# A change to a kernel

A Trainium2 kernel in raw Bass. Each change is traced through the code before it is run; then its result is given, and at the end why.

## The inputs

From the reference program:

~~~python
kernel_name = 'mk_vit_tower_d1_tok_img256_r4_a9f777'
~~~

The reference program's inputs, by name, type and shape:

~~~text
x: float32 [16, 1, 128, 512]
L0_tok_W: float32 [64, 64]
L0_tok_b: float32 [64]
L0_tok_pos_embed: float32 [1, 1024, 64]
L0_attn_kln_weight: float32 [8, 1, 8]
L0_attn_kln_bias: float32 [8, 1, 8]
L0_attn_vln_weight: float32 [8, 1, 8]
L0_attn_vln_bias: float32 [8, 1, 8]
L0_ffn_gate_w: float32 [64, 16]
L0_ffn_gate_b: float32 [16]
L0_ffn_w1: float32 [16, 64, 128]
L0_ffn_b1: float32 [16, 128]
L0_ffn_w2: float32 [16, 128, 64]
L0_ffn_b2: float32 [16, 64]
L0_ffn_gamma: float32 [64]
L0_ffn_beta: float32 [64]
~~~

## The kernel

This version passes the check below. Parts that the changes do not touch are left out, as marked.

~~~python
from contextlib import ExitStack
import concourse.bass as bass
from concourse import mybir
F32 = mybir.dt.float32
U32 = mybir.dt.uint32
ALU = mybir.AluOpType
ACT = mybir.ActivationFunctionType
AX_X = mybir.AxisListType.X
P = 128
B = 16
N = 1024
T = N // P
C = 64
HEADS = 8
HD = C // HEADS
GROUPS = T * HEADS
NE = 16
FH = 128
UN = P // NE
CHUNKS = FH // UN
W = 512
TILES = N // W
TT = W // P
STEP = CHUNKS * TILES
BANKS = 7
GRING = STEP
RRING = 4
EPS = 1e-5
# ... lines 29 to 34 stand in the diff
    return g // TURN * len(POOL_SLOTS) + sum(x <= g % TURN for x in POOL_SLOTS)
def dve_gated(g):
    return g + 1 - pool_gated(g)
def has(batch):
    return 0 <= batch < B
def tower(nc, patches, tok_w, pos, vectors, kv_weight, kv_bias, per_row, w1, w2, b2, fixed, gates_turned,
          tokens_mem, x_mem, y_mem, embed_mem, out):
    with ExitStack() as ctx:
        def sb(name, shape, dt=F32):
            return ctx.enter_context(nc.sbuf_tensor(name, shape, dt))
        def sem(name):
            return ctx.enter_context(nc.semaphore(name))
        fixed_sb = sb("fixed_sb", [P, 2 * P + NE + T + 1])
        eye = fixed_sb[:, 0:P]
# ... lines 49 to 60 left out
        kaug = kvaug[:, 0:2 * C]
        vaug = kvaug[:, 2 * C:3 * C]
        kwv = sb("kwv", [C, 2])
        gw2 = sb("gw2", [P, 2 * NE])
# ... lines 65 to 77 stand in the diff
        b2x = sb("b2x", [P, C])
        b2y = sb("b2y", [P, C])
        one8 = sb("one8", [P, T])
        epsc = sb("epsc", [P, 1])
        warm = sb("warm", [P, 1])
        xin = [sb(f"xin{i}", [P, W]) for i in range(2)]
# ... lines 84 to 121 left out
        xs = [sb(f"xs{i}", [P, W]) for i in range(2)]
# ... lines 123 to 129 left out
        wt1 = sb("wt1", [P, T])
        wt2 = sb("wt2", [P, T])
        hit1 = sb("hit1", [P, T * NE])
        hit2 = sb("hit2", [P, T * NE])
        gat1 = sb("gat1", [P, T * NE])
# ... lines 135 to 141 stand in the diff
        yt = sb("yt", [P, W])
        yc = sb("yc", [P, T * C])
        sq3 = sb("sq3", [P, T * C])
# ... lines 145 to 157 left out
        ps = [ctx.enter_context(nc.psum_tensor(f"ps{i}", [P, W], F32)) for i in range(BANKS)]
        py = ctx.enter_context(nc.psum_tensor("py", [P, W], F32))
        pos_in, embed_in, ffn_in = sem("pos_in"), sem("embed_in"), sem("ffn_in")
# ... lines 161 to 169 stand in the diff
            sem(x) for x in ("embedded", "h_ready", "sums_ready", "hmean_ready", "mean1_ready"))
        sum1_ready, hc_ready, sq1_ready, hss_ready, sqt_ready, ss1_ready, std1_ready, hstd_ready = (
            sem(x) for x in ("sum1_ready", "hc_ready", "sq1_ready", "hss_ready", "sqt_ready",
                             "ss1_ready", "std1_ready", "hstd_ready"))
        rstd1_ready, den_ready, rden_ready, n_ready, hcen_ready = (
            sem(x) for x in ("rstd1_ready", "den_ready", "rden_ready", "n_ready", "hcen_ready"))
        ht_turned, ht_copied = sem("ht_turned"), sem("ht_copied")
        m_done, m_copied, t_done, t_copied, kv_done, am0_ready, am_ready = (
            sem(x) for x in ("m_done", "m_copied", "t_done", "t_copied", "kv_done", "am0_ready",
                             "am_ready"))
        attended, osc_ready, h2_ready, halves_ready, stats_ready = (
            sem(x) for x in ("attended", "osc_ready", "h2_ready", "halves_ready", "stats_ready"))
        std2_ready, nmean2_ready, rstd2_ready, shift2_ready, xn_ready, hb_ready = (
            sem(x) for x in ("std2_ready", "nmean2_ready", "rstd2_ready", "shift2_ready", "xn_ready",
                             "hb_ready"))
        x_turned, xs_ready = sem("x_turned"), sem("xs_ready")
        biased_ready = sem("biased_ready")
        logits_done, logit_ready, top_ready, topi_ready, topf_ready, gap_ready, egap_ready = (
            sem(x) for x in ("logits_done", "logit_ready", "top_ready", "topi_ready", "topf_ready",
                             "gap_ready", "egap_ready"))
# ... lines 190 to 196 stand in the diff
        gated_dve, gated_pool = sem("gated_dve"), sem("gated_pool")
        y_pairs = sem("y_pairs")
        x0_ready = sem("x0_ready")
        e32_ready, e_out, e_in = sem("e32_ready"), sem("e_out"), sem("e_in")
        ht32_ready, x32_ready, y32_ready = (sem(x) for x in ("ht32_ready", "x32_ready", "y32_ready"))
        ht_out, x_out, y_out, ht_in, x_in, f_in = (
            sem(x) for x in ("ht_out", "x_out", "y_out", "ht_in", "x_in", "f_in"))
        yc_ready, ss3_ready, std3_ready = (sem(x) for x in ("yc_ready", "ss3_ready", "std3_ready"))
        rstd3_ready, yn_ready, yg_ready, res_ready = (
            sem(x) for x in ("rstd3_ready", "yn_ready", "yg_ready", "res_ready"))
        y_half, end_copied, end_turned, end_y_ready, end_sq_ready, end_ss_ready = (
            sem(x) for x in ("y_half", "end_copied", "end_turned", "end_y_ready", "end_sq_ready", "end_ss_ready"))
        end_std_ready, end_rstd_ready, end_yg_ready, end_res_ready = (
            sem(x) for x in ("end_std_ready", "end_rstd_ready", "end_yg_ready", "end_res_ready"))
        def half_of(half):
            return slice(half * W // 2, (half + 1) * W // 2)
        def blocks_of(half):
            return range(half * TT, (half + 1) * TT)
        def wait(eng, s, value):
            if value > 0:
                eng.wait_ge(s, value)
        def pairs(buf):
            return buf[:, :].rearrange("p (j q) -> p j q", q=P)
        def gates_of(par, tile, first=0, last=TT):
# ... lines 221 to 227 left out
        def block_of(t):
            return slice(t * C, (t + 1) * C)
        def heads(buf):
            return buf[:, :].rearrange("p (g d) -> p g d", d=HD)
        def per_block(small, n=C):
            return small[:, :].unsqueeze(2).to_broadcast([P, T, n])
# ... lines 234 to 242 left out
        def _(sp):
# ... lines 244 to 251 left out
            def gates_to_memory(k):
                sp.wait_ge(gates32_ready, k)
                wait(sp, gates_in, UN * 16 * (k - 1))
                sp.dma_start(gates_turned[:, :], gates32[:, :]).then_inc(gates_out, 16)
            def gates_from_memory(k, par):
                sp.wait_ge(gates_out, 16 * k)
                wait(sp, y_pairs, CHUNKS * (k - 1))
# ... lines 259 to 310 left out
            sp.dma_start(kvaug[C:C + 1, :], kv_bias.unsqueeze(0)).then_inc(embed_in, 16)
            sp.dma_start(b1s[:, :], per_row[:, NE:NE + CHUNKS]).then_inc(b1_in, 16)
# ... lines 313 to 316 left out
            sp.dma_start(w2f[:, :], w2[:, :]).then_inc(w2_in, 16)
# ... lines 318 to 350 left out
        def _(pool):
            nc.gpsimd.memset(b2f[:, :], 0.0).then_inc(zero_ready, 1)
# ... lines 353 to 357 left out
            pool.dma_start(b2f[0:NE, :], b2[:, :]).then_inc(b2_in, 16)
            def center_tokens(k):
# ... lines 360 to 365 left out
                nc.gpsimd.tensor_tensor(blocks(hcen), blocks(h[k % 3]), per_block(nmean1),
                                        ALU.add).then_inc(hcen_ready, 1)
            def add_attention(k):
# ... lines 369 to 371 left out
                nc.gpsimd.tensor_tensor(h2[:, :], osc[:, :], h[k % 3][:, :], ALU.add).then_inc(h2_ready, 1)
# ... lines 373 to 376 left out
            def gate_sum(k):
                pool.wait_ge(egap_ready, k + 1)
                wait(pool, wt1_ready, k)
                nc.gpsimd.tensor_tensor(gden[:, :], egap[:, :], one8[:, :], ALU.add).then_inc(gden_ready, 1)
            def experts(buf):
                return buf[:, :].rearrange("p (t e) -> p t e", e=NE)
            def weigh_experts(k):
# ... lines 384 to 405 stand in the diff
                wait(pool, xn_ready, k)
                nc.gpsimd.tensor_tensor(shift2[:, :], nmean2[:, :], rstd2[:, :],
                                        ALU.mult).then_inc(shift2_ready, 1)
            def add_beta(k):
                pool.wait_ge(h2_ready, k + 1)
                wait(pool, res_ready, k - 3)
                nc.gpsimd.tensor_tensor(blocks(hb[k % 4]), blocks(h2), over_blocks(bet),
                                        ALU.add).then_inc(hb_ready, 1)
            def times_gamma(k):
                pool.wait_ge(yn_ready, k + 1)
                wait(pool, res_ready, k)
                nc.gpsimd.tensor_tensor(blocks(yg), blocks(yn), over_blocks(gam),
                                        ALU.mult).then_inc(yg_ready, 1)
            def add_residual(k):
                pool.wait_ge(yg_ready, k + 1)
                wait(pool, stored, 16 * k)
                nc.gpsimd.tensor_tensor(res[:, :], yg[:, :], hb[k % 4][:, :], ALU.add).then_inc(res_ready, 1)
            def gate_chunk(s, par, q):
                g = STEP * s + q
                n = pool_gated(g)
# ... lines 426 to 429 left out
                else:
                    pool.wait_ge(gates_in, UN * 16 * s)
                nc.gpsimd.tensor_tensor(pairs(hg[g % GRING]), pairs(rl[n % RRING]), gates_of(par, q % TILES),
                                        ALU.mult).then_inc(gated_pool, 1)
            def bias_products():
                pool.wait_ge(w2_in, 16)
                pool.wait_ge(b1_in, 16)
                nc.gpsimd.tensor_tensor(wb[:, :].rearrange("p (n c) -> p n c", c=C),
# ... lines 438 to 462 stand in the diff
                    exp_gap(s + 1)
                    gate_sum(s + 1)
# ... lines 465 to 470 stand in the diff
                    times_gamma(s - 1)
                    add_residual(s - 1)
                if has(s + 2):
                    shift_again(s + 2)
            pipeline(step)
        @block.scalar
        def _(act):
            act.dma_start(wt[:, :], tok_w[:, :]).then_inc(wt_in, 16)
            act.dma_start(vectors_sb[:, :], vectors.unsqueeze(0).to_broadcast([P, 3 * C + NE])).then_inc(pos_in, 16)
# ... lines 480 to 482 left out
            def square_heads(k):
                act.wait_ge(hc_ready, k + 1)
# ... lines 485 to 490 left out
            def roots(k):
# ... lines 492 to 494 left out
                nc.scalar.activation(std1[:, :], ss1[:, :], ACT.Sqrt, bias=epsc[:, 0:1],
                                     scale=1.0 / C).then_inc(std1_ready, 1)
                act.wait_ge(hss_ready, k + 1)
                nc.scalar.activation(hstd[:, :], hss[:, :], ACT.Sqrt,
                                     scale=1.0 / (HD - 1)).then_inc(hstd_ready, 1)
            def copy_ht(k):
                act.wait_ge(ht_turned, k + 1)
                wait(act, attended, k)
                nc.scalar.activation(ht[:, :], ps[1][:, :], ACT.Copy).then_inc(ht_copied, 1)
            def copy_m(k):
                act.wait_ge(m_done, k + 1)
                nc.scalar.activation(maug[:, :], ps[5][0:C + 1, 0:C + 1], ACT.Copy).then_inc(m_copied, 1)
            def copy_t(k):
                act.wait_ge(t_done, k + 1)
                nc.scalar.activation(tm[:, :], ps[5][0:C + 1, 0:C], ACT.Copy).then_inc(t_copied, 1)
            def root_again(k):
                act.wait_ge(stats_ready, k + 1)
                wait(act, rstd2_ready, k)
                wait(act, shift2_ready, k)
                nc.scalar.activation(std2[:, :], stats2[:, :, 1], ACT.Sqrt,
                                     bias=epsc[:, 0:1]).then_inc(std2_ready, 1)
                nc.scalar.activation(nmean2[:, :], stats2[:, :, 0], ACT.Copy,
                                     scale=-1.0).then_inc(nmean2_ready, 1)
            def normalise_again(k):
                act.wait_ge(shift2_ready, k + 1)
                wait(act, yc_ready, k - 2)
                if k <= 4:
                    wait(act, x_turned, k - 2)
                else:
                    act.wait_ge(x32_ready, k - 4)
                for t in range(T // 2 if k == 0 else 0, T):
                    last = nc.scalar.activation(xn[k % 3][:, block_of(t)], h2[:, block_of(t)], ACT.Identity,
                                                bias=shift2[:, t:t + 1], scale=rstd2[:, t:t + 1])
                last.then_inc(xn_ready, 1)
# ... lines 529 to 540 stand in the diff
                nc.scalar.activation(gates_of(par, half), pairs(ps[3 + half]), ACT.Copy).then_inc(g_copied, 1)
            def add_gate_bias_rows(k):
                act.wait_ge(logits_done, k + 1)
                nc.scalar.activation(ps[4][:, P:2 * P], ps[4][:, 0:P], ACT.Identity,
                                     bias=gbias_rows).then_inc(biased_ready, 1)
            def square_last(k):
                act.wait_ge(yc_ready, k + 1)
                for t in range(T):
                    last = nc.scalar.activation(sq3[:, block_of(t)], yc[:, block_of(t)], ACT.Square,
                                                accum_out=ss3[:, t:t + 1])
                last.then_inc(ss3_ready, 1)
            def root_last(k):
                act.wait_ge(ss3_ready, k + 1)
                wait(act, rstd3_ready, k)
                nc.scalar.activation(std3[:, :], ss3[:, :], ACT.Sqrt, bias=epsc[:, 0:1],
                                     scale=1.0 / C).then_inc(std3_ready, 1)
            def scale_last(k):
                act.wait_ge(rstd3_ready, k + 1)
                wait(act, yg_ready, k)
                for t in range(T):
                    last = nc.scalar.activation(yn[:, block_of(t)], yc[:, block_of(t)], ACT.Copy,
                                                scale=rstd3[:, t:t + 1])
                last.then_inc(yn_ready, 1)
            def relu(s, q):
                g = STEP * s + q
                n = pool_gated(g)
                c = q // TILES
                act.wait_ge(s_done, g + 1)
                wait(act, gated_pool, n - RRING)
                nc.scalar.activation(rl[n % RRING][:, :], ps[bank_of(g)][:, :], ACT.Relu,
                                     bias=b1s[:, c:c + 1]).then_inc(relu_done, 1)
# ... lines 572 to 580 stand in the diff
            square_heads(0)
            square_tokens(0)
# ... lines 583 to 592 stand in the diff
            square_heads(2)
            root_again(0)
            normalise_again(0)
            copy_m(1)
# ... lines 597 to 616 stand in the diff
                    add_gate_bias_rows(s + 1)
                if has(s - 1):
                    square_last(s - 1)
# ... lines 620 to 624 left out
                if has(s + 2):
                    root_again(s + 2)
                if has(s + 3):
                    roots(s + 3)
                if has(s + 2):
                    normalise_again(s + 2)
# ... lines 631 to 635 left out
            for half in range(2):
                act.wait_ge(y_half, half + 1)
                nc.scalar.activation(yt[:, half_of(half)], (py, ps[2])[half][:, 0:W // 2],
                                     ACT.Copy).then_inc(end_copied, 1)
# ... lines 640 to 643 left out
                nc.scalar.activation(end_std[:, half * TT:(half + 1) * TT], end_ss[:, half * TT:(half + 1) * TT],
                                     ACT.Sqrt, bias=epsc[:, 0:1], scale=1.0 / C).then_inc(end_std_ready, 1)
        @block.vector
        def _(dve):
            dve.wait_ge(pos_in, 2 * 16)
            nc.vector.tensor_tensor(blocks(posb), blocks(posb), over_blocks(tokb),
                                    ALU.add).then_inc(pos_ready, 1)
            dve.wait_ge(pos_ready, 1)
            def kv_diagonals():
                dve.wait_ge(embed_in, 3 * 16)
                nc.vector.tensor_scalar(kaug[0:C, :].rearrange("p (n c) -> p n c", n=2),
                                        eye[0:C, 0:C].unsqueeze(1).to_broadcast([C, 2, C]), kwv[:, 0:1],
                                        None, ALU.mult).then_inc(kv_weights, 1)
                nc.vector.tensor_scalar(vaug[0:C, :], eye[0:C, 0:C], kwv[:, 1:2], None,
                                        ALU.mult).then_inc(kv_weights, 1)
            def add_position(k, bank=6):
                dve.wait_ge(embedded, k + 1)
                wait(dve, h2_ready, k - 2)
                nc.vector.tensor_tensor(h[k % 3][:, :], ps[bank][:, :], posb[:, :], ALU.add).then_inc(h_ready, 1)
            def add_position_from_memory(k):
                dve.wait_ge(e_in, 16 * (k - 3))
                wait(dve, h2_ready, k - 2)
                nc.vector.tensor_tensor(h[k % 3][:, :], emb[:, :], posb[:, :], ALU.add).then_inc(h_ready, 1)
            def head_sums(k):
                dve.wait_ge(h_ready, k + 1)
                nc.vector.tensor_reduce(hsum[:, :], heads(h[k % 3]), AX_X, ALU.add).then_inc(sums_ready, 1)
            def token_sums(k):
                dve.wait_ge(sums_ready, k + 1)
                nc.vector.tensor_reduce(sum1[:, :], hsum[:, :].rearrange("p (t g) -> p t g", g=HEADS),
                                        AX_X, ALU.add).then_inc(sum1_ready, 1)
                nc.vector.tensor_scalar(hmean[:, :], hsum[:, :], 1.0 / HD, None,
                                        ALU.mult).then_inc(hmean_ready, 1)
            def token_mean(k):
                dve.wait_ge(sum1_ready, k + 1)
                wait(dve, hcen_ready, k)
                nc.vector.tensor_scalar(nmean1[:, :], sum1[:, :], -1.0 / C, None,
                                        ALU.mult).then_inc(mean1_ready, 1)
            def center_heads(k):
                dve.wait_ge(hmean_ready, k + 1)
                nc.vector.tensor_tensor(heads(hc[k % 2]), heads(h[k % 3]), per_head(hmean),
                                        ALU.subtract).then_inc(hc_ready, 1)
            def head_squares(k):
                dve.wait_ge(sq1_ready, k + 1)
                wait(dve, hstd_ready, k)
                nc.vector.tensor_reduce(hss[:, :], heads(sq1), AX_X, ALU.add).then_inc(hss_ready, 1)
            def token_squares(k):
                dve.wait_ge(sqt_ready, k + 1)
                wait(dve, std1_ready, k)
                nc.vector.tensor_reduce(ss1[:, :], blocks(sqt), AX_X, ALU.add).then_inc(ss1_ready, 1)
# ... lines 693 to 697 left out
            def head_denominators(k):
                dve.wait_ge(std1_ready, k + 1)
                dve.wait_ge(hstd_ready, k + 1)
                nc.vector.scalar_tensor_tensor(groups(den), per_block(std1, HEADS), EPS, groups(hstd),
                                               ALU.mult, ALU.add).then_inc(den_ready, 1)
# ... lines 703 to 705 left out
            def normalise_heads(k):
                dve.wait_ge(rden_ready, k + 1)
                wait(dve, m_done, k)
                nc.vector.tensor_tensor(
# ... lines 710 to 712 left out
                    .to_broadcast([P, T, HEADS, HD]), ALU.mult).then_inc(n_ready, 1)
            def attention_matrix(k):
                dve.wait_ge(kv_done, k + 1)
                nc.vector.tensor_tensor(am0[:, :].rearrange("p (n c) -> p n c", n=2),
                                        ps[5][:, 0:C].unsqueeze(1).to_broadcast([P, 2, C]),
                                        mask_n[:, :].rearrange("p (n c) -> p n c", n=2),
                                        ALU.mult).then_inc(am0_ready, 1)
            def add_identity(k):
                dve.wait_ge(am0_ready, k + 1)
                wait(dve, attended, k)
                nc.vector.tensor_tensor(am[:, :], am0[:, :], eye[:, :], ALU.add).then_inc(am_ready, 1)
            def scale_attention(k, par):
                dve.wait_ge(attended, k + 1)
                wait(dve, h2_ready, k)
                nc.vector.tensor_tensor(blocks(osc), blocks(ps[6]), per_block(rstd1[par]),
                                        ALU.mult).then_inc(osc_ready, 1)
            def statistics(k, half):
                if half == 0:
                    dve.wait_ge(h2_ready, k + 1)
                for t in range(half * TT, half * TT + TT):
                    last = nc.vector.bn_stats(halves[:, t, :], h2[:, t * C:(t + 1) * C])
                last.then_inc(halves_ready, 1)
            def aggregate(k):
                dve.wait_ge(halves_ready, 2 * k + 2)
                wait(dve, nmean2_ready, k)
                wait(dve, std2_ready, k)
                for t in range(T):
                    last = nc.vector.bn_aggr(stats2[:, t, :], halves[:, t, :])
                last.then_inc(stats_ready, 1)
            def scale_again(k):
                dve.wait_ge(std2_ready, k + 1)
                wait(dve, xn_ready, k)
                nc.vector.reciprocal(rstd2[:, :], std2[:, :]).then_inc(rstd2_ready, 1)
# ... lines 746 to 751 left out
            def experts(buf):
                return buf[:, :].rearrange("p (t e) -> p t e", e=NE)
            def add_gate_bias(k):
                dve.wait_ge(logits_done, k + 1)
                nc.vector.tensor_tensor(experts(logit), ps[4][:, 0:T * NE].rearrange("p (t e) -> p t e", e=NE),
                                        over_blocks(gbias, NE), ALU.add).then_inc(logit_ready, 1)
            def turn_logits_32(k):
                dve.wait_ge(biased_ready, k)
                nc.vector.transpose(logit[:, :], ps[4][:, P:2 * P]).then_inc(logit_ready, 1)
# ... lines 761 to 774 left out
                last.then_inc(topi_ready, 1)
            def places_as_floats(k):
                dve.wait_ge(topi_ready, k + 1)
                nc.vector.tensor_copy(topf[:, :, :], topi[:, :, 0:2]).then_inc(topf_ready, 1)
            def mark_experts(k):
                dve.wait_ge(topf_ready, k + 1)
                wait(dve, gates_ready, k)
                for hit, n in ((hit1, 0), (hit2, 1)):
                    last = nc.vector.tensor_tensor(
                        hit[:, :].rearrange("p (t e) -> p t e", e=NE), over_blocks(expert_no, NE),
                        topf[:, :, n:n + 1].to_broadcast([P, T, NE]), ALU.is_equal)
                last.then_inc(hits_ready, 1)
            def first_weight(k):
# ... lines 788 to 793 stand in the diff
                nc.vector.transpose(ht32[:, :], hcen[:, :]).then_inc(ht32_ready, 1)
            def turn_x_32(k):
                dve.wait_ge(xn_ready, k + 1)
                wait(dve, x_out, P // 32 * 16 * (k - 2))
                nc.vector.transpose(x32[:, :], xn[k % 3][:, :]).then_inc(x32_ready, 1)
            def turn_embedding_32(k):
                dve.wait_ge(embedded, k + 1)
                wait(dve, e_out, 8 * 16 * (k - 4))
                for n, bank in enumerate((6, 3)):
                    last = nc.vector.transpose(e32[:, n * W // 2:(n + 1) * W // 2], ps[bank][:, 0:W // 2])
                last.then_inc(e32_ready, 1)
            def turn_y_32(k):
                dve.wait_ge(y_pairs, CHUNKS * (k + 1))
                wait(dve, y_out, P // 32 * 16 * k)
                nc.vector.transpose(y32[:, :], py[:, :]).then_inc(y32_ready, 1)
            def turn_gates_32(k):
                dve.wait_ge(gates_ready, k + 1)
                wait(dve, gates_out, 16 * (k - 1))
                nc.vector.transpose(gates32[:, :], gates[:, :]).then_inc(gates32_ready, 1)
            def gate_chunk(s, par, q):
                g = STEP * s + q
                c = q // TILES
                dve.wait_ge(s_done, g + 1)
                wait(dve, y_pairs, (g - GRING) // 2 + 1)
                if s == 0:
                    dve.wait_ge(g_copied, q % TILES + 1)
                else:
                    dve.wait_ge(gates_in, UN * 16 * s)
                if s == 0 and q == 0:
                    dve.wait_ge(nb1_ready, 1)
                nc.vector.scalar_tensor_tensor(pairs(hg[g % GRING]), pairs(ps[bank_of(g)]), nb1[:, c:c + 1],
# ... lines 825 to 846 stand in the diff
                dve.wait_ge(bias_means, 1)
                for n, row in enumerate((b2x, b2y)):
                    nc.vector.scalar_tensor_tensor(row[:, :], b2m[:, n:n + 1].to_broadcast([P, C]), -1.0 / C,
                                                   b2c[:, n * C:(n + 1) * C], ALU.mult,
                                                   ALU.add).then_inc(out_weights, 1)
            def add_ffn(k):
# ... lines 853 to 857 left out
                nc.vector.tensor_tensor(yc[:, :], f[:, :], xn[k % 3][:, :], ALU.add).then_inc(yc_ready, 1)
# ... lines 859 to 881 left out
            add_identity(0)
# ... lines 883 to 891 left out
            statistics(0, 0)
            statistics(0, 1)
            aggregate(0)
            normalise_heads(1)
            scale_again(0)
# ... lines 897 to 903 stand in the diff
            normalise_heads(2)
            add_gate_bias(0)
            top_values(0)
            top_gap(0)
            attention_matrix(1)
            add_identity(1)
            top_places(0)
# ... lines 911 to 925 stand in the diff
                if has(s):
# ... lines 927 to 932 stand in the diff
                    scale_attention(s + 2, par)
                if has(s + 1):
                    top_values(s + 1)
# ... lines 936 to 979 left out
            for half in range(2):
# ... lines 981 to 983 left out
                nc.vector.tensor_tensor(end_y[:, half_of(half)], ps[1 + 2 * half][:, 0:W // 2],
                                        xn[(B - 1) % 3][:, half_of(half)], ALU.add).then_inc(end_y_ready, 1)
                dve.wait_ge(end_sq_ready, half + 1)
                nc.vector.tensor_reduce(end_ss[:, few], end_sq[:, half_of(half)].rearrange("p (t c) -> p t c", c=C),
                                        AX_X, ALU.add).then_inc(end_ss_ready, 1)
# ... lines 989 to 997 left out
                nc.vector.tensor_tensor(end_res[:, half_of(half)], end_yg[:, half_of(half)],
                                        hb[(B - 1) % 4][:, half_of(half)], ALU.add).then_inc(end_res_ready, 1)
        @block.tensor
        def _(pe):
            pe.wait_ge(wt_in, 16)
            def slot_read(g):
                if on_pool(g):
                    pe.wait_ge(relu_done, pool_gated(g))
                else:
                    pe.wait_ge(gated_dve, dve_gated(g))
            def bank_after_slot(s, n):
                if has(s):
                    slot_read(STEP * s + n)
            def embed_patches(k, par, bank=6):
                pe.wait_ge(loaded, 16 * (k + 1))
# ... lines 1013 to 1018 stand in the diff
                last.then_inc(embedded, 1)
            def keep_busy(n):
                for _ in range(n):
                    nc.tensor.matmul(ps[0][:, 0:P], wt[:, :], wt[:, :], start=True, stop=True)
            def embed_channels(k, par):
                pe.wait_ge(loaded, 16 * (k + 1))
                pe.wait_ge(osc_ready, k - 1)
                for g in range(2):
                    for n, bank in enumerate((6, 3)):
                        rows = slice(n * C, (n + 1) * C)
                        last = nc.tensor.matmul(ps[bank][g * C:(g + 1) * C, 0:W // 2], wt[rows, rows],
# ... lines 1030 to 1049 left out
            def times_v(k):
                if k == 0:
                    pe.wait_ge(kv_weights, 2)
                pe.wait_ge(m_copied, k + 1)
                nc.tensor.matmul(ps[5][0:C + 1, 0:C], maug[:, :], vaug[:, :], start=True,
                                 stop=True).then_inc(t_done, 1)
# ... lines 1056 to 1059 left out
            def attention(k):
# ... lines 1061 to 1066 left out
                if k < 3:
                    pe.wait_ge(h_ready, k + 2)
# ... lines 1069 to 1078 left out
            def turn_x(k, bank=4):
                pe.wait_ge(xn_ready, k + 1)
                if k == 0:
                    pe.wait_ge(x0_ready, 1)
                    pe.wait_ge(h_ready, 2)
                else:
                    bank_after_slot(k - 1, 29)
                for j in range(TT):
                    last = nc.tensor.transpose(ps[bank][:, j * P:(j + 1) * P], xn[k % 3][:, j * P:(j + 1) * P], eye[:, :])
                last.then_inc(x_turned, 1)
            def gate_logits(k, par):
# ... lines 1090 to 1093 left out
                if k == 0:
                    for j in range(TT):
                        last = nc.tensor.matmul(ps[4][:, 2 * j * NE:2 * (j + 1) * NE], xs[par][:, j * P:(j + 1) * P],
                                                gw2[:, :], start=True, stop=True)
                else:
                    for j in range(TT):
                        last = nc.tensor.matmul(ps[4][2 * j * NE:2 * (j + 1) * NE, 0:P], gw2[:, :],
# ... lines 1101 to 1113 stand in the diff
                    pe.wait_ge(ht_copied, 3)
# ... lines 1115 to 1121 stand in the diff
                    pe.wait_ge(e32_ready, min(s, B - 4))
                if n == 4:
                    pe.wait_ge(logit_ready, s + 1)
# ... lines 1125 to 1133 stand in the diff
                g = STEP * s + q
                c = q // TILES
                if q >= BANKS:
# ... lines 1137 to 1143 left out
                rows = slice(q % TILES * C, (q % TILES + 1) * C)
                nc.tensor.matmul(ps[bank_of(g)][:, :], w1f[rows, c * P:(c + 1) * P], xs[par][rows, :],
                                 start=True, stop=True).then_inc(s_done, 1)
            def combine(s, par, c):
                g = STEP * s + TILES * c
                pe.wait_ge(gated_dve, dve_gated(g + 1))
                pe.wait_ge(gated_pool, pool_gated(g + 1))
                if c == 0:
                    wait(pe, y32_ready, s)
                    if s == 0:
                        pe.wait_ge(centred, 1)
# ... lines 1155 to 1158 left out
                if c == CHUNKS - 2:
                    if s == 0:
                        pe.wait_ge(out_weights, 2)
# ... lines 1162 to 1166 left out
            def combine_half(par, c, half):
                g = STEP * (B - 1) + TILES * c
                y = (py, ps[2])[half]
                pe.wait_ge(gated_dve, dve_gated(g + 1))
                pe.wait_ge(gated_pool, pool_gated(g + 1))
# ... lines 1172 to 1184 left out
            def turn_half(half):
                pe.wait_ge(end_copied, half + 1)
                for j in range(TT // 2):
                    i = half * TT // 2 + j
                    last = nc.tensor.transpose(ps[1 + 2 * half][:, j * P:(j + 1) * P], yt[:, i * P:(i + 1) * P],
                                               eye[:, :])
                last.then_inc(end_turned, 1)
            keep_busy(6)
            embed_patches(0, 0)
            embed_patches(1, 1, bank=4)
            keep_busy(6)
            turn_tokens(0)
            embed_patches(2, 0, bank=2)
            keep_busy(4)
            gram(0)
            keep_busy(2)
            times_v(0)
            times_k(0)
            turn_tokens(1)
# ... lines 1204 to 1210 stand in the diff
            gate_logits(0, 0)
            times_k(1)
# ... lines 1213 to 1227 stand in the diff
                        hidden(s, par, q)
                if s == 0:
                    turn_x(1, bank=1)
# ... lines 1231 to 1237 left out
                if has(s) and has(s + 1):
                    for c in range(CHUNKS):
# ... lines 1240 to 1305 left out
~~~

## The check

Each version is built for the chip and then run in the instruction-level simulator with its race detector on. The run must end, and the outputs must be finite and agree with the reference within bounds. A version can fail by a data race, a semaphore race, a deadlock, NaN or inf, wrong values, a read of memory that it has not written, or a refusal by the build. The simulator fills memory that was never written with NaN and refuses most reads of bytes that still belong to an earlier tile.

## Change 1, to the kernel above

~~~diff
--- before.py
+++ after.py
@@ -29,6 +29,7 @@
 TURN = 8
 AHEAD = 3
 POOL_SLOTS = (1, 3, 5)
+STATISTICS_AFTER, ROOT_AFTER, SCALE_AFTER, SHIFT_AFTER, NORMALISE_AFTER = 3, 3, 7, 4, 6
 def on_pool(g):
     return g % TURN in POOL_SLOTS
 def pool_gated(g):
@@ -65,13 +66,14 @@
         b1s = sb("b1s", [P, CHUNKS])
         w1f = sb("w1f", [P, CHUNKS * P])
         w2f = sb("w2f", [P, CHUNKS * C])
-        w2m = sb("w2m", [P, CHUNKS])
+        w2c = sb("w2c", [P, C])
         nw2m = sb("nw2m", [P, CHUNKS])
         w2s = sb("w2s", [P, CHUNKS * C])
         nb1 = sb("nb1", [P, CHUNKS])
         wb = sb("wb", [P, CHUNKS * C])
         wbs = sb("wbs", [P, C])
-        wbt = sb("wbt", [P, C])
+        wbh = sb("wbh", [P, 2 * C])
+        wbt = wb[:, 3 * C:4 * C]
         b2f = sb("b2f", [P, C])
         b2m = sb("b2m", [P, 2])
         b2c = sb("b2c", [P, 2 * C])
@@ -135,7 +137,6 @@
         gat2 = sb("gat2", [P, T * NE])
         gates = sb("gates", [P, T * NE])
         gates32 = sb("gates32", [P, T * NE])
-        spread = sb("spread", [P, N])
         gt = [sb(f"gt{i}", [P, N]) for i in range(2)]
         rl = [sb(f"rl{i}", [P, W]) for i in range(RRING)]
         hg = [sb(f"hg{i}", [P, W]) for i in range(GRING)]
@@ -161,9 +162,9 @@
         wt_in, b1_in, w2_in, b2_in = sem("wt_in"), sem("b1_in"), sem("w2_in"), sem("b2_in")
         pos_ready, kv_weights, ones_ready, zero_ready = (
             sem(x) for x in ("pos_ready", "kv_weights", "ones_ready", "zero_ready"))
-        nb1_ready, means_ready, nmeans_ready, centred, products_ready, bias_summed, out_weights = (
-            sem(x) for x in ("nb1_ready", "means_ready", "nmeans_ready", "centred", "products_ready", "bias_summed",
-                             "out_weights"))
+        nb1_ready, nmeans_ready, centred, products_ready, products_folded, bias_summed, out_weights = (
+            sem(x) for x in ("nb1_ready", "nmeans_ready", "centred", "products_ready", "products_folded",
+                             "bias_summed", "out_weights"))
         bias_added, bias_means = sem("bias_added"), sem("bias_means")
         loaded, stored, one8_ready = sem("loaded"), sem("stored"), sem("one8_ready")
         embedded, h_ready, sums_ready, hmean_ready, mean1_ready = (
@@ -190,7 +191,6 @@
         gden_ready, wt1_ready, wt2_ready, hits_ready, gats_ready, gates_ready = (
             sem(x) for x in ("gden_ready", "wt1_ready", "wt2_ready", "hits_ready", "gats_ready",
                              "gates_ready"))
-        spread_ready = sem("spread_ready")
         g_turned, g_copied = sem("g_turned"), sem("g_copied")
         gates32_ready, gates_out, gates_in = (sem(x) for x in ("gates32_ready", "gates_out", "gates_in"))
         s_done, relu_done = sem("s_done"), sem("relu_done")
@@ -384,22 +384,17 @@
                 pool.wait_ge(wt1_ready, k + 1)
                 pool.wait_ge(hits_ready, k + 1)
                 if k == 1:
-                    pool.wait_ge(spread_ready, 1)
+                    pool.wait_ge(g_turned, 2)
                 wait(pool, gates32_ready, k - 1)
                 nc.gpsimd.tensor_tensor(wt2[:, :], egap[:, :], wt1[:, :], ALU.mult).then_inc(wt2_ready, 1)
-                nc.gpsimd.tensor_tensor(experts(gat1), experts(hit1), per_block(wt1, NE),
-                                        ALU.mult).then_inc(gats_ready, 1)
+                if k > 0:
+                    nc.gpsimd.tensor_tensor(experts(gat1), experts(hit1), per_block(wt1, NE),
+                                            ALU.mult).then_inc(gats_ready, 1)
                 pool.wait_ge(wt2_ready, k + 1)
                 nc.gpsimd.tensor_tensor(experts(gat2), experts(hit2), per_block(wt2, NE),
                                         ALU.mult).then_inc(gats_ready, 1)
                 pool.wait_ge(gats_ready, 2 * k + 2)
-                if k == 0:
-                    def by_place(buf):
-                        return buf[:, :].rearrange("p (j n e) -> p j n e", n=TILES, e=NE)
-                    nc.gpsimd.tensor_tensor(gates[:, :].rearrange("p (e n j) -> p j n e", n=TILES, j=TT),
-                                            by_place(gat1), by_place(gat2), ALU.add).then_inc(gates_ready, 1)
-                else:
-                    nc.gpsimd.tensor_tensor(gates[:, :], gat1[:, :], gat2[:, :], ALU.add).then_inc(gates_ready, 1)
+                nc.gpsimd.tensor_tensor(gates[:, :], gat1[:, :], gat2[:, :], ALU.add).then_inc(gates_ready, 1)
             def shift_again(k):
                 pool.wait_ge(rstd2_ready, k + 1)
                 pool.wait_ge(nmean2_ready, k + 1)
@@ -438,25 +433,40 @@
                                         w2f[:, :].rearrange("p (n c) -> p n c", c=C),
                                         b1s[:, :].unsqueeze(2).to_broadcast([P, CHUNKS, C]),
                                         ALU.mult).then_inc(products_ready, 1)
+            def bias_sums():
+                pool.wait_ge(products_ready, 1)
+                nc.gpsimd.tensor_tensor(wb[:, 0:8 * C], wb[:, 0:8 * C], wb[:, 8 * C:16 * C],
+                                        ALU.add).then_inc(products_folded, 1)
+                pool.wait_ge(products_folded, 1)
+                nc.gpsimd.tensor_tensor(wb[:, 0:4 * C], wb[:, 0:4 * C], wb[:, 4 * C:8 * C],
+                                        ALU.add).then_inc(products_folded, 1)
+                pool.wait_ge(products_folded, 2)
+                nc.gpsimd.tensor_tensor(wbh[:, :], wb[:, 0:2 * C], wb[:, 2 * C:4 * C],
+                                        ALU.add).then_inc(products_folded, 1)
+                pool.wait_ge(products_folded, 3)
+                nc.gpsimd.tensor_tensor(wbs[:, :], wbh[:, 0:C], wbh[:, C:2 * C], ALU.add).then_inc(bias_summed, 1)
             center_tokens(0)
             center_tokens(1)
             center_tokens(2)
             add_attention(0)
+            pool.wait_ge(hc_ready, 3)
+            add_beta(0)
             shift_again(0)
             pool.wait_ge(x0_ready, 1)
-            add_beta(0)
             bias_products()
             exp_gap(0)
             gate_sum(0)
             weigh_experts(0)
             add_attention(1)
-            shift_again(1)
-            add_beta(1)
             def step(s, par):
                 if has(s):
                     for q in range(STEP):
                         if on_pool(q):
                             gate_chunk(s, par, q)
+                        if s == 0 and pool_gated(q) == SHIFT_AFTER and on_pool(q):
+                            shift_again(1)
+                if s == 0:
+                    add_beta(1)
                 if has(s + 2):
                     add_attention(s + 2)
                 if has(s + 1):
@@ -465,6 +475,8 @@
                     weigh_experts(s + 1)
                 if has(s + 3):
                     center_tokens(s + 3)
+                if s == 0:
+                    bias_sums()
                 if has(s + 2):
                     add_beta(s + 2)
                 if has(s - 1):
@@ -529,12 +541,6 @@
             def copy_x(k, par, bank=4):
                 act.wait_ge(x_turned, k + 1)
                 nc.scalar.activation(xs[par][:, :], ps[bank][:, :], ACT.Copy).then_inc(xs_ready, 1)
-            def spread_gates(k):
-                act.wait_ge(gates_ready, k + 1)
-                wait(act, g_turned, 2 * k)
-                nc.scalar.activation(spread[:, :].rearrange("p (t u e) -> p t u e", u=UN, e=NE),
-                                     gates[:, :].rearrange("p (e t) -> p t e", t=T).unsqueeze(2)
-                                     .to_broadcast([P, T, UN, NE]), ACT.Copy).then_inc(spread_ready, 1)
             def copy_gates(k, par, half):
                 act.wait_ge(g_turned, 2 * k + half + 1)
                 wait(act, y_pairs, CHUNKS * (k - 1))
@@ -572,9 +578,16 @@
             def negate_b1():
                 act.wait_ge(b1_in, 16)
                 nc.scalar.activation(nb1[:, :], b1s[:, :], ACT.Copy, scale=-1.0).then_inc(nb1_ready, 1)
-            def centre_out_weights():
-                act.wait_ge(nmeans_ready, 1)
-                for c in range(CHUNKS):
+            def out_weight_means(first, last_c):
+                if first == 0:
+                    act.wait_ge(w2_in, 16)
+                for c in range(first, last_c):
+                    last = nc.scalar.activation(w2c[:, :], w2f[:, block_of(c)], ACT.Copy, scale=-1.0 / C,
+                                                accum_out=nw2m[:, c:c + 1])
+                last.then_inc(nmeans_ready, 1)
+            def centre_out_weights(first, last_c):
+                act.wait_ge(nmeans_ready, 2)
+                for c in range(first, last_c):
                     last = nc.scalar.activation(w2s[:, block_of(c)], w2f[:, block_of(c)], ACT.Identity,
                                                 bias=nw2m[:, c:c + 1])
                 last.then_inc(centred, 1)
@@ -583,10 +596,12 @@
             roots(0)
             copy_ht(0)
             negate_b1()
+            out_weight_means(0, CHUNKS // 2)
             copy_m(0)
             copy_t(0)
             square_heads(1)
             square_tokens(1)
+            out_weight_means(CHUNKS // 2, CHUNKS)
             roots(1)
             copy_ht(1)
             square_tokens(2)
@@ -597,20 +612,23 @@
             roots(2)
             copy_x(0, 0)
             copy_t(1)
-            centre_out_weights()
+            centre_out_weights(0, CHUNKS // 2)
+            copy_ht(2)
             copy_m(2)
-            copy_ht(2)
             copy_t(2)
-            spread_gates(0)
+            centre_out_weights(CHUNKS // 2, CHUNKS)
             copy_gates(0, 0, 0)
             copy_gates(0, 0, 1)
-            root_again(1)
-            normalise_again(1)
             def step(s, par):
                 if has(s):
                     for q in range(STEP):
                         if on_pool(q):
                             relu(s, q)
+                        if s == 0 and on_pool(q):
+                            if pool_gated(q) == ROOT_AFTER:
+                                root_again(1)
+                            if pool_gated(q) == NORMALISE_AFTER:
+                                normalise_again(1)
                 if s == 0:
                     copy_x(1, 1, bank=1)
                 if has(s + 1):
@@ -788,6 +806,11 @@
                 dve.wait_ge(gden_ready, k + 1)
                 wait(dve, gats_ready, 2 * k)
                 nc.vector.reciprocal(wt1[:, :], gden[:, :]).then_inc(wt1_ready, 1)
+            def weigh_first_experts():
+                dve.wait_ge(wt1_ready, 1)
+                dve.wait_ge(hits_ready, 1)
+                nc.vector.tensor_tensor(experts(gat1), experts(hit1), per_block(wt1, NE),
+                                        ALU.mult).then_inc(gats_ready, 1)
             def turn_tokens_32(k):
                 dve.wait_ge(hcen_ready, k + 1)
                 wait(dve, ht_out, P // 32 * 16 * (k - 3))
@@ -825,22 +848,11 @@
                                                gates_of(par, q % TILES), ALU.max, ALU.mult).then_inc(gated_dve, 1)
             def by_chunk(buf):
                 return buf[:, :].rearrange("p (n c) -> p n c", c=C)
-            def out_weight_means():
-                dve.wait_ge(w2_in, 16)
-                nc.vector.tensor_reduce(w2m[:, :], by_chunk(w2f), AX_X, ALU.add).then_inc(means_ready, 1)
-                dve.wait_ge(means_ready, 1)
-                nc.vector.tensor_scalar(nw2m[:, :], w2m[:, :], -1.0 / C, None, ALU.mult).then_inc(nmeans_ready, 1)
-            def out_bias_sums():
-                dve.wait_ge(products_ready, 1)
-                nc.vector.tensor_reduce(wbs[:, :], wb[:, :].rearrange("p (n c) -> p c n", c=C), AX_X,
-                                        ALU.add).then_inc(bias_summed, 1)
-                nc.vector.tensor_reduce(wbt[:, :], wb[:, :].rearrange("p (r m c) -> p c r m", m=TURN // TILES, c=C)
-                                        [:, :, :, TURN // TILES - 1], AX_X, ALU.add).then_inc(bias_summed, 1)
             def out_bias():
                 dve.wait_ge(b2_in, 16)
-                dve.wait_ge(bias_summed, 2)
+                dve.wait_ge(bias_summed, 1)
                 nc.vector.tensor_tensor(b2c[:, 0:C], wbs[:, :], b2f[:, :], ALU.add).then_inc(bias_added, 1)
-                nc.vector.tensor_tensor(b2c[:, C:2 * C], wbt[:, :], b2f[:, :], ALU.add).then_inc(bias_added, 1)
+                nc.vector.tensor_tensor(b2c[:, C:2 * C], wbt, b2f[:, :], ALU.add).then_inc(bias_added, 1)
                 dve.wait_ge(bias_added, 2)
                 nc.vector.tensor_reduce(b2m[:, :], b2c[:, :].rearrange("p (n c) -> p n c", c=C), AX_X,
                                         ALU.add).then_inc(bias_means, 1)
@@ -897,7 +909,7 @@
             normalise_half_of_first()
             head_squares(2)
             token_squares(2)
-            out_weight_means()
+            add_position(3, bank=2)
             token_scale(2, 0)
             head_denominators(2)
             invert_heads(2)
@@ -911,15 +923,9 @@
             places_as_floats(0)
             mark_experts(0)
             first_weight(0)
+            weigh_first_experts()
             scale_attention(1, 1)
-            out_bias_sums()
-            statistics(1, 0)
-            statistics(1, 1)
-            aggregate(1)
-            scale_again(1)
             def step(s, par):
-                if s == 0:
-                    add_position(3)
                 if has(s + 2):
                     attention_matrix(s + 2)
                     add_identity(s + 2)
@@ -927,6 +933,13 @@
                     for q in range(STEP):
                         if not on_pool(q):
                             gate_chunk(s, par, q)
+                        if s == 0 and not on_pool(q):
+                            if dve_gated(q) == STATISTICS_AFTER:
+                                statistics(1, 0)
+                                statistics(1, 1)
+                                aggregate(1)
+                            if dve_gated(q) == SCALE_AFTER:
+                                scale_again(1)
                 if has(s + 1):
                     turn_logits_32(s + 1)
                 if has(s + 2):
@@ -1013,6 +1026,8 @@
                 if bank == 6:
                     wait(pe, osc_ready, k - 1)
                     wait(pe, h_ready, k)
+                if k == 3:
+                    pe.wait_ge(h_ready, 3)
                 for j in range(TT):
                     last = nc.tensor.matmul(ps[bank][:, j * P:(j + 1) * P], xin[par][:, j * P:(j + 1) * P],
                                             wt[:, :], start=True, stop=True)
@@ -1101,13 +1116,14 @@
                                                 xs[par][:, j * P:(j + 1) * P], start=True, stop=True,
                                                 skip_group_check=True)
                 last.then_inc(logits_done, 1)
-            def turn_gates(k, half):
-                pe.wait_ge(spread_ready, k + 1)
+            def turn_gates(half):
+                pe.wait_ge(gates_ready, 1)
                 pe.wait_ge(logit_ready, 1)
                 for j in range(TT):
-                    b = TT * half + j
-                    last = nc.tensor.transpose(ps[3 + half][:, j * P:(j + 1) * P],
-                                               spread[:, b * P:(b + 1) * P], eye[:, :])
+                    t = TILES * j + half
+                    last = nc.tensor.matmul(ps[3 + half][:, j * P:(j + 1) * P],
+                                            gates[:, t * NE:(t + 1) * NE].unsqueeze(1).to_broadcast([P, UN, NE]),
+                                            eye[:, :], start=True, stop=True)
                 last.then_inc(g_turned, 1)
             def small_read(s, n):
                 if n == 1 and s == 0:
@@ -1115,7 +1131,7 @@
                 if n == 1 and s == 1:
                     pe.wait_ge(xs_ready, 2)
                 if n == 2 and s == 0:
-                    pe.wait_ge(h_ready, 3)
+                    pe.wait_ge(h_ready, 4)
                 if n in (3, 4) and s == 0:
                     pe.wait_ge(g_copied, n - 2)
                 elif n == 3:
@@ -1125,9 +1141,7 @@
                 if n == 5:
                     pe.wait_ge(am0_ready, min(s + 3, B))
                 if n == 6:
-                    if s == 0:
-                        pe.wait_ge(h_ready, 4)
-                    else:
+                    if s > 0:
                         pe.wait_ge(e32_ready, min(s, B - 4))
                     pe.wait_ge(osc_ready, min(s + 2, B))
             def hidden(s, par, q):
@@ -1204,7 +1218,7 @@
             attention(0)
             keep_busy(20)
             gram(1)
-            keep_busy(5)
+            embed_patches(3, 1, bank=2)
             turn_x(0)
             times_v(1)
             keep_busy(3)
@@ -1213,15 +1227,13 @@
             turn_tokens(2)
             keep_busy(2)
             gram(2)
+            times_v(2)
             attention(1)
-            times_v(2)
-            keep_busy(4)
-            embed_patches(3, 1)
             times_k(2)
             for q in range(AHEAD):
                 hidden(0, 0, q)
-            turn_gates(0, 0)
-            turn_gates(0, 1)
+            turn_gates(0)
+            turn_gates(1)
             def step(s, par):
                 if has(s):
                     for q in range(AHEAD if s == 0 else 0, STEP):
~~~

### Trace

1. Hunks in diff order.
- Constants: five "after" positions.
- Buffers: `w2m` leaves, `w2c` and `wbh` arrive; `wbt` becomes `wb[:, 3C:4C]`; `spread` leaves.
- Semaphores: `means_ready` and `spread_ready` leave, `products_folded` arrives.
- Pool: `weigh_experts` makes gat1 only for k > 0 and drops the k = 0 permutation; `bias_sums` is added; `add_beta` and `shift_again(1)` move.
- ACT: `spread_gates` goes; `out_weight_means` arrives and `centre_out_weights` splits in two; `copy_ht(2)` goes ahead of `copy_m(2)`; `root_again(1)` and `normalise_again(1)` move into step 0.
- DVE: `weigh_first_experts` added, mean and bias sums removed, `add_position(3, bank=2)` moved early, statistics(1) moved into step 0.
- PE: embed 3 uses bank 2 with an `h_ready` wait; `turn_gates` is a matmul on broadcast gates; `small_read` waits change; `times_v(2)` goes ahead of `attention(1)`.

2. Bias folding. CHUNKS = 128/8 = 16. The first fold makes block i = i + (i+8) for i in 0..7. The second makes block 3 = 3+7+11+15, which is the old `wbt` selection (m = 3 of 4). `wbh` and `wbs` then give the total of all 16. The three additions after the first fold wait on `products_folded` 1, 2, 3. DVE waits `bias_summed` 1, which follows all three. Block 3 is not written after fold 2. Values and order agree.

3. Output-weight means. `activation(Copy, scale=-1/C, accum_out=nw2m[:, c])` sums to -mean, the old value. The first call waits `w2_in`; the second is later on the same queue. `centre_out_weights` waits `nmeans_ready` 2, matching two increments. `w2c` is rewritten 16 times by one strict-FIFO engine and never read.

4. Does `pe.wait_ge(centred, 1)` leave chunks 8..15 uncovered? The second centring stands before `copy_gates(0, 0, 0)` on ACT. `combine` waits `gated_dve`, whose first DVE gate chunk waited `g_copied` 1. ACT is strict FIFO by the Trainium skill's PSUM page, and the code's `last.then_inc` idiom rests on that order. The write is behind that chain; lines 1155-1158 are left out but are not needed.

5. Gates at k = 0. Old `spread` for block b = TT*half + j took column e*T + b, where the old permuted gates stored place (e, n, j), so b = n*4 + j meant token block 2j + n. New t = TILES*j + half is the same block in plain order. The lhsT is [P, 8, 16] with step 0 over u, giving 128 columns. `out = lhsT.T @ eye` gives row u*16+e, the same replicated layout. PE waits `gates_ready` 1. `weigh_experts(1)` waits `g_turned` 2 before it proceeds to overwrite gates, so that reuse is covered too.

6. gat1 at k = 0. `weigh_first_experts` waits `wt1_ready` 1 and `hits_ready` 1, and increments `gats_ready`; Pool adds one for gat2 and waits 2. Both increments are required before the wait at 2 passes. `weigh_first_experts` reads `hit1` and `wt1` through `experts` on DVE, all defined.

7. Embed 3 in bank 2. PE waits `h_ready` 3, so `add_position(2)` has read the bank. DVE `add_position(3, bank=2)` waits `embedded` 4 and `h2_ready` 1; the latter is already met, since `statistics(0, 0)` waited for it. Hidden slot 2 now waits `h_ready` 4 before overwriting bank 2. Slot 6 still waits `osc_ready` 2, the last reader of bank 6. The loading of patch 3 by SP lies in left-out lines.

8. Preamble order of ACT against PE, since both were permuted. ACT after the change:
 `copy_t(1)`, `centre_out_weights(0, 8)`, `copy_ht(2)`, `copy_m(2)`, `copy_t(2)`.
 PE after the change:
 `turn_tokens(2)`, `keep_busy(2)`, `gram(2)`, `times_v(2)`, `attention(1)`, `times_k(2)`.
 The waits concerned:
 - `copy_ht(k)`: `act.wait_ge(ht_turned, k + 1)` and `wait(act, attended, k)`. At k = 2: `ht_turned` >= 3, `attended` >= 2.
 - `times_v(k)`: `pe.wait_ge(m_copied, k + 1)`. At k = 2: `m_copied` >= 3.
 - `copy_m(k)` increments `m_copied` once per call.
 - `scale_attention(k)` waits `attended` k + 1, so each `attention` call adds one.

9. Running it by hand. PE has executed `attention(0)` only: `attended` = 1. `turn_tokens(2)` brings `ht_turned` to 3. PE issues `gram(2)`, then meets `times_v(2)` with `m_copied` = 2 (from `copy_m(0)` and `copy_m(1)`); it needs 3. ACT passes `copy_t(1)` and the centring, then meets `copy_ht(2)`: `ht_turned` 3 is met, `attended` is 1 and 2 is needed. The second increment can only come from `attention(1)`, behind `times_v(2)` on PE. The third `m_copied` can only come from `copy_m(2)`, behind `copy_ht(2)` on ACT.

10. Can anything break the cycle? Could another `attention` precede it? The preamble is printed from `attention(0)` through `turn_gates(1)`, and `attention(1)` occurs once, after `times_v(2)`. Could another `copy_m` precede it? ACT's calls are `copy_m(0)`, `copy_m(1)`, `copy_m(2)`, the last after `copy_ht(2)`. A wait holds its in-order instruction stream, so neither side advances. Before the change, PE ran `attention(1)` ahead of `times_v(2)`, and ACT ran `copy_m(2)` ahead of `copy_ht(2)`. Either new order alone would leave no cycle; together they close one.

11. Other moves, briefly. `root_again(1)` after three Pool slots needs statistics placed after three DVE slots. Pool's shift follows four slots and `normalise_again(1)` follows six, with scale after seven DVE slots. These lie after the stuck point and cannot be reached.

12. Weighing. The folding, means, gates and bank-2 move hold in the printed code. The ACT/PE cycle on `attended` and `m_copied` is independent of timing and occurs in the preamble before any output of step 0. The forecast is a hang, with PE at `times_v(2)` and ACT at `copy_ht(2)`.

Verdict before the run: it deadlocks (chance of passing: 2 in 100).

### Result

The version was refused by the build.

~~~text
AssertionError: matmul: the stationary operand (lhsT) lowers to [[128, 128], [0, 8], [1, 16]], which must be a [K, M] pattern with exactly one free dimension (got 3 dims including the partition dim); slice or rearrange lhsT so its free dims merge (the compiler back end: "RHS AP can only have one free dimension")
  line 1315, in kernel: tower(nc, *args, gates_turned, tokens_mem, x_mem, y_mem, embed_mem, out)
  line 1013, in tower: @block.tensor
  line 1235, in _: turn_gates(0)
  line 1124, in turn_gates: last = nc.tensor.matmul(ps[3 + half][:, j * P:(j + 1) * P],
~~~

## Trying a fix

The build refuses the stationary operand of `turn_gates`. `gates[:, t * NE:(t + 1) * NE]` repeated over `UN` is [128, 128], [0, 8], [1, 16]: three dims with the partitions. Step 0 over 8 and step 1 over 16 cannot merge into one free dimension. The changed `lhsT` line set it off, and step 5 missed it. The repair can use 128 adjacent columns per block. Pool's sum for batch 0 can write the eight copies itself, without the ACT pass. `gt[1]` is [P, N] and takes no new space; its first fill from memory likely follows `gates_out`, hence `gates32_ready`, `gates_ready` 2 and `weigh_experts(1)`'s wait for `g_turned` 2. The cycle found in steps 8 to 10 is mended too: `copy_m(2)` goes back ahead of `copy_ht(2)`.

~~~diff
--- before.py
+++ after.py
@@ -395,5 +395,11 @@
                                         ALU.mult).then_inc(gats_ready, 1)
                 pool.wait_ge(gats_ready, 2 * k + 2)
-                nc.gpsimd.tensor_tensor(gates[:, :], gat1[:, :], gat2[:, :], ALU.add).then_inc(gates_ready, 1)
+                if k == 0:
+                    def repeated(buf):
+                        return experts(buf).unsqueeze(2).to_broadcast([P, T, UN, NE])
+                    nc.gpsimd.tensor_tensor(gt[1][:, :].rearrange("p (t u e) -> p t u e", u=UN, e=NE),
+                                            repeated(gat1), repeated(gat2), ALU.add).then_inc(gates_ready, 1)
+                else:
+                    nc.gpsimd.tensor_tensor(gates[:, :], gat1[:, :], gat2[:, :], ALU.add).then_inc(gates_ready, 1)
             def shift_again(k):
                 pool.wait_ge(rstd2_ready, k + 1)
@@ -614,6 +620,6 @@
             copy_t(1)
             centre_out_weights(0, CHUNKS // 2)
+            copy_m(2)
             copy_ht(2)
-            copy_m(2)
             copy_t(2)
             centre_out_weights(CHUNKS // 2, CHUNKS)
@@ -1123,5 +1129,5 @@
                     t = TILES * j + half
                     last = nc.tensor.matmul(ps[3 + half][:, j * P:(j + 1) * P],
-                                            gates[:, t * NE:(t + 1) * NE].unsqueeze(1).to_broadcast([P, UN, NE]),
+                                            gt[1][:, t * P:(t + 1) * P],
                                             eye[:, :], start=True, stop=True)
                 last.then_inc(g_turned, 1)
~~~

Each stationary block becomes 128 adjacent columns with the same values and row order, and `gates_ready` still counts one per batch. `times_v(2)` gets its third `m_copied` before ACT waits for `attended` 2, so that cycle opens. The risks are an early use of `gt[1]` in left-out lines, the four-dimensional broadcast on Pool, and a wait in the unprinted parts of step 0, such as `out_bias` against `bias_sums`. A pass is more likely than not. Chance of passing: 72 in 100.

The patched version failed with a data race.

~~~text
RaceCondition: Single-core race (core 0)
WRITE(w2c) without proper synchronization with prior op WRITE(w2c) which is Activation instruction #11, but this WRITE is only synchronized with Activation instructions through #6.
Prior Instruction I-2230 : ACT Activation wait:S[w2_in]>=16 out=[dt.float32@w2c_set:[[64, 128], [1, 64]], dt.float32@nw2m_set:[[16, 128], [1, 1]]] in=[dt.float32@w2f_set:[[1024, 128], [1, 64]], 0, -0.015625, 0] func=ActivationFunctionType.Copy 
[cut]
~~~

### A second try, on top of the first

The first fault is gone: the build took the new stationary operand, and the run reached the simulator. The race on `w2c` was hidden behind it. The sixteen activations of `out_weight_means` all write `w2c[:, :]`, and only the last of each eight increments `nmeans_ready`. ACT waits on nothing between them, so its clock of itself stands at #6 when a write meets that of #11. Step 2's sibling claim in step 3, that queue order on one engine is enough, was wrong. The message is cut after the prior instruction. A repair can give each write its own bytes, or a wait or an explicit drain. `w2s` has 16 blocks of 64 columns, is unused until `centre_out_weights`, and both calls of that wait for `nmeans_ready` 2, after all sixteen writes. `nw2m` already has separate columns.

~~~diff
--- before.py
+++ after.py
@@ -67,5 +67,4 @@
         w1f = sb("w1f", [P, CHUNKS * P])
         w2f = sb("w2f", [P, CHUNKS * C])
-        w2c = sb("w2c", [P, C])
         nw2m = sb("nw2m", [P, CHUNKS])
         w2s = sb("w2s", [P, CHUNKS * C])
@@ -589,5 +588,5 @@
                     act.wait_ge(w2_in, 16)
                 for c in range(first, last_c):
-                    last = nc.scalar.activation(w2c[:, :], w2f[:, block_of(c)], ACT.Copy, scale=-1.0 / C,
+                    last = nc.scalar.activation(w2s[:, block_of(c)], w2f[:, block_of(c)], ACT.Copy, scale=-1.0 / C,
                                                 accum_out=nw2m[:, c:c + 1])
                 last.then_inc(nmeans_ready, 1)
~~~

The sixteen unused products now go to disjoint blocks, and the centred weights overwrite them only after the wait for `nmeans_ready` 2. `combine` reads `w2s` behind `centred` and `g_copied`, both later on ACT. No wait or count changes, and the space shrinks. What remains is a third fault behind this one: the use of `gt[1]` in left-out lines, the moves within step 0, or a wait for `bias_summed` in an unprinted place. Chance of passing: 73 in 100.

The patched version passed the check.

The pass confirms the build form of the stationary operand, the preamble order and the separate bytes. The patch cures both faults for the check and was not run on a chip. Nothing read `w2c`, so the race on it could not change an output. The second try's "ACT waits on nothing between them" is false: `copy_m(0)` and others wait between the two calls. Taking `gt[1]` rested on left-out lines. It gives up `copy_ht(2)` ahead of `copy_m(2)`, a hunk no run tested alone.

## Why change 1 failed

The build decides this case by the rule in its message: without `perf_mode=DoubleRow`, as here, it accepts a stationary operand only as a [K, M] pattern with one free dimension, and a repeat of step 0 cannot be merged with the run inside it. Before the change, `spread_gates` wrote the repeats out into `spread`, so the transpose read a contiguous slice.

The run after it showed a second fault. For the race detector, two writes by ACT to the same bytes need a wait that covers the first or an explicit drain between them, even when nothing reads them. The matmuls of `keep_busy` on PE rewrite `ps[0][:, 0:P]` with no wait between them and pass. The means used to come from one `tensor_reduce` and one `tensor_scalar` on DVE, which needed no scratch for a discarded product.

On a chip. The build refuses this version, so no program exists and nothing reaches a chip.

The trace in hindsight. Step 5 went wrong. It wrote "The lhsT is [P, 8, 16] with step 0 over u, giving 128 columns" and checked the values and the reuse of `gates`, but not the form of the operand. Step 12 then said that the gates hold and ranked a run-time hang first, although a build refusal comes before any run.

Step 3 went wrong as well. It found that `w2c` is "rewritten 16 times by one strict-FIFO engine and never read" and let it stand. The check's race detector does not take queue order alone as order between two such writes.

The cycle of steps 8 to 10 follows from the printed waits, but no run showed it: the build refused the version, and the first try already had `copy_m(2)` ahead of `copy_ht(2)`. In the patched version the third `m_copied` no longer waits behind `attended` 2.

To carry over. When a materialised repeat is replaced by a broadcast view passed as a matmul's stationary operand, write out its lowered [step, count] pairs and check that the free dimensions merge into one, before checking its values. Then check that ACT does not rewrite a new scratch buffer without a wait or an explicit drain, even if nothing reads it.
